# A change to a kernel

A Trainium2 kernel in raw Bass. Each change is traced through the code before it is run; then its result is given, and at the end why.

## The inputs

The reference program's inputs, by name, type and shape:

~~~text
L0_attn_hidden_states: float32 [2, 512, 256]
L0_attn_Wq: float32 [256, 2048]
L0_attn_Wk: float32 [256, 2048]
L0_attn_Wv: float32 [256, 2048]
L0_attn_Wo: float32 [2048, 256]
L0_attn_bo: float32 [256]
L0_ffn_router_w: float32 [256, 8]
L0_ffn_gate_w: float32 [8, 256, 256]
L0_ffn_up_w: float32 [8, 256, 256]
L0_ffn_down_w: float32 [8, 256, 256]
L0_ffn_shared_gate_w: float32 [256, 256]
L0_ffn_shared_up_w: float32 [256, 256]
L0_ffn_shared_down_w: float32 [256, 256]
L1_attn_Wqkv: float32 [256, 384]
L1_attn_bqkv: float32 [384]
L1_attn_Wo: float32 [256, 256]
L1_attn_bo: float32 [256]
L1_ffn_router_w: float32 [256, 8]
L1_ffn_gate_w: float32 [8, 256, 256]
L1_ffn_up_w: float32 [8, 256, 256]
L1_ffn_down_w: float32 [8, 256, 256]
L1_ffn_shared_gate_w: float32 [256, 256]
L1_ffn_shared_up_w: float32 [256, 256]
L1_ffn_shared_down_w: float32 [256, 256]
~~~

## The kernel

This version passes the check below. Parts that the changes do not touch are left out, as marked.

~~~python
from contextlib import ExitStack
import concourse.bass as bass
from concourse import mybir
F32 = mybir.dt.float32
F32R = mybir.dt.float32r
BF16 = mybir.dt.bfloat16
I32 = mybir.dt.int32
U32 = mybir.dt.uint32
ALU = mybir.AluOpType
ACT = mybir.ActivationFunctionType
AX = mybir.AxisListType
P = 128
B, S, D = 2, 512, 256
NT = B * S // P
TB = S // P
KC = D // P
# ... lines 17 to 36 left out
NQ, NKV, HD = 32, 8, 8
GH = NQ // NKV
QKV = HD * (NQ + 2 * NKV)
KEND = HD * (NQ + NKV)
HW = 32
NKT = B * NKV // GH
Q_AT, K_AT, LO_AT = (0, 1), (0, 2), (2, 1)
MAXAT, MAXN = 3 * HD, 3
# ... lines 45 to 50 stand in the diff
        def sem(name):
            return ctx.enter_context(nc.semaphore(name))
        def at(name, shape, dt, where):
            n = 1
            for d in shape[1:]:
                n *= d
            size = n * (2 if dt == BF16 else 4)
            t = nc.alloc_sbuf_tensor_at(name, shape, dt, offset=where[0])
            where[0] += (size + 31) // 32 * 32
            assert where[0] <= LIMIT, (name, where[0], LIMIT, here[0])
            return t
# ... lines 62 to 70 left out
        xT = at("xT", [P, KC, B * S], F32, here)
# ... lines 72 to 74 left out
        ones = at("ones", [P, P], F32, here)
# ... lines 76 to 132 left out
        l1 = [me[0]]
# ... lines 134 to 159 left out
        pr = [at(f"pr{i}", [P, GH, S], F32, l1) for i in range(3)]
        qkv = at("qkv", [P, NT, QKV], F32, l1)
        oT = at("oT", [P, S], F32, l1)
        kT = [at(f"kT{n}", [P, S], F32R, l1) for n in range(NKT)]
        l1[0] = max(l1[0], me[0])
# ... lines 165 to 173 stand in the diff
        mp = at("mp", [P, MAXN, TB * GH], BF16, l1)
        dn = at("dn", [P, TB, GH], F32, l1)
        qT1 = [at(f"qT1_{i}", [P, S], F32R, l1_in_y) for i in range(2)]
        qT2 = [at(f"qT2_{i}", [P, S], F32R, l1_in_y) for i in range(2)]
        psum = ctx.enter_context(nc.psum_tensor("psum", [P, 8 * 512], F32))
        ps = [psum[:, i * 512:(i + 1) * 512] for i in range(8)]
        sorted_x = [nc.dram_tensor(f"sorted_x{l}", [SORTED, D + 2], F32).ap() for l in range(2)]
        routed_y = [nc.dram_tensor(f"routed_y{l}", [SORTED + B * S, D], F32).ap() for l in range(2)]
        x_loaded = [sem(f"x_loaded{i}") for i in range(NT // 2)]
        small_loaded = sem("small_loaded")
        consts = sem("consts")
        const_casts = sem("const_casts")
        zeroed = sem("zeroed")
        var_ready, rstd_ready = ([sem(f"{n}_{of}") for of in "xy"] for n in ("var_ready", "rstd_ready"))
        dve_chain = sem("dve_chain")
        xn_ready = [sem(f"xn_ready{h_}") for h_ in range(2)]
        xT_made, xT_ready = sem("xT_made"), sem("xT_ready")
        numbered = sem("numbered")
        x_summed = sem("x_summed")
        last_summed = sem("last_summed")
        stored = sem("stored")
        w_loaded = {n: sem(f"w_loaded_{n}") for n in ("k", "q", "v", "o")}
        w_hi_ready, w_lo_ready = ({n: sem(f"w_{p}_{n}") for n in "kq"} for p in ("hi", "lo"))
        split_hi, split_lo, xT_lo_ready = sem("split_hi"), sem("split_lo"), sem("xT_lo_ready")
        product = sem("product")
        act_done, dve_done = sem("act_done"), sem("dve_done")
        ksum_ready = sem("ksum_ready")
        rec_zeroed = sem("rec_zeroed")
        rec_ready = sem("rec_ready")
        q_hi_ready, q_lo_ready = sem("q_hi_ready"), sem("q_lo_ready")
        out_done = sem("out_done")
        y_ready = sem("y_ready")
        pool_chain = sem("pool_chain")
        def per_layer(name):
            return [sem(f"{name}{l}") for l in range(2)]
# ... lines 209 to 215 left out
        xg_loaded = [[sem(f"xg_loaded{l}_{i}") for i in range(NXG)] for l in range(2)]
        xgT_made, xgT_ready = per_layer("xgT_made"), per_layer("xgT_ready")
        gu_made, silu_ready, h_ready = per_layer("gu_made"), per_layer("silu_ready"), per_layer("h_ready")
        hT_made, hT_ready = per_layer("hT_made"), per_layer("hT_ready")
        d_made, yr_ready = per_layer("d_made"), per_layer("yr_ready")
# ... lines 221 to 226 stand in the diff
        l1_loaded = sem("l1_loaded")
        turned = sem("turned")
        s1_made, max_read, max_ready = sem("s1_made"), sem("max_read"), sem("max_ready")
        s2_made, exp_ready = sem("s2_made"), sem("exp_ready")
# ... lines 231 to 237 stand in the diff
            nc.tensor.matmul(o, lhs[0], rhs[0], start=start, stop=False, **kw)
            nc.tensor.matmul(o, lhs[0], rhs[1], start=False, stop=False, **kw)
            return nc.tensor.matmul(o, lhs[1], rhs[0], start=False, stop=stop, **kw)
        HEAD = [("Q", 0, j) for j in range(2, CH)] + [("G", 0, c) for c in range(KC)]
# ... lines 242 to 263 left out
        def bank(s, n):
            return ps[PRODUCTS.index((s, n)) % BANKS]
        acc = [[ps[4 + 2 * b + i] for i in range(2)] for b in range(B)]
        def load(eng, dst, src, s):
            return eng.dma_start(dst, src).then_inc(s, 16)
        def sync_program(sp):
# ... lines 270 to 272 left out
            cols = {n: a[f"L0_attn_W{n}"].rearrange("(c p) n -> p c n", p=P) for n in "kqv"}
            rows = a["L0_attn_Wo"].rearrange("(j p) n -> p j n", p=P)
            stage = {"k": wk_f, "q": wq_f, "v": wv_f, "o": wo_f}
            for s in range(NS):
# ... lines 277 to 279 left out
                load(sp, stage["k"][:], cols["k"][:, :, s * SL:(s + 1) * SL], w_loaded["k"])
# ... lines 281 to 368 left out
        def gpsimd_program(pool):
# ... lines 370 to 375 left out
            def weight_lo(n, s):
                full, hi, lo = {"k": (wk_f, wk_hi, wk_lo), "q": (wq_f, wq_hi, wq_lo)}[n]
# ... lines 378 to 380 left out
                g.tensor_tensor(lo[:], full[:], hi[:].bitcast(F32), ALU.subtract).then_inc(w_lo_ready[n], 1)
            g.iota(row_base[:], pattern=[[REGION, E]], base=0, channel_multiplier=0,
                   allow_small_or_imprecise_dtypes=True).then_inc(consts, 1)
            g.memset(ones[:], 1.0).then_inc(consts, 1)
# ... lines 385 to 423 left out
        def pool_rstd(pool, of, p, half):
            sl = slice(half * TB, (half + 1) * TB)
# ... lines 426 to 432 left out
        def pool_l1(pool):
            g = nc.gpsimd
            g.memset(vals[:], 0.0).then_inc(l1_consts, 1)
            for b in range(B):
                g.memset(ks[b][:, :, :, MAXAT:HW], 0.0).then_inc(l1_consts, 1)
                g.memset(qs[b][:, :, :, MAXAT:HW], 0.0).then_inc(l1_consts, 1)
            pool.wait_ge(l1_consts, 5)
            for b in range(B):
                g.memset(ks[b][:, :, :, MAXAT:MAXAT + MAXN], 1.0).then_inc(l1_consts, 1)
            g.memset(vals[:, :, :, HD:HD + 1], 1.0).then_inc(l1_consts, 1)
        L1_CONSTS = 8
        def order_heads(pool):
            g = nc.gpsimd
            pool.wait_ge(l1_loaded, 48)
            rows = [(wqkv[:, c], wqkv_in[:, c]) for c in range(KC)] + [(bqkv[:], bqkv_in[:])]
            for to, src in rows:
                for s_ in range(2):
# ... lines 450 to 456 stand in the diff
            for half in range(2):
                sl = slice(half * TB, (half + 1) * TB)
                pool.wait_ge(split_hi, half + 1)
                g.tensor_tensor(xn_lo[:, sl], xn[:, sl], xn_hi[:, sl].bitcast(F32), ALU.subtract).then_inc(split_lo, 1)
# ... lines 461 to 466 left out
            for s in range(NS):
                for b in range(B):
                    pool.wait_ge(dve_done, dve_through(s, ("K", b, TB - 1)))
                    hi, lo = k_hi[b][:].bitcast(F32), k_lo[b][:].bitcast(F32)
# ... lines 471 to 474 left out
                    link(g.tensor_tensor(ksum_t[:], hi[:, 0:2], hi[:, 2:4], ALU.add))
                    link(g.tensor_tensor(ksum[b][:], lo[:, 0], lo[:, 1], ALU.add))
                    link(g.tensor_tensor(ksum_t[:, 1], ksum_t[:, 0], ksum_t[:, 1], ALU.add))
                    link(g.tensor_tensor(ksum_t[:, 0], lo[:, 2], lo[:, 3], ALU.add))
                    link(g.tensor_tensor(ksum_t[:, 0], ksum_t[:, 0], ksum[b][:], ALU.add))
                    g.tensor_tensor(ksum[b][:], ksum_t[:, 0], ksum_t[:, 1], ALU.add).then_inc(ksum_ready, 1)
# ... lines 481 to 483 left out
            for b in range(B):
                for j in range(CH):
# ... lines 486 to 488 left out
                    g.tensor_tensor(q_lo[b][:, j], q[b][:, j], q_hi[b][:, j].bitcast(F32),
                                    ALU.subtract).then_inc(q_lo_ready, 1)
        def pool_moe(pool, l):
# ... lines 492 to 496 left out
            for half in range(2):
                sl = slice(half * TB, (half + 1) * TB)
                pool.wait_ge(xn_ready[half], (2 * l + 2) * TB)
                pool.wait_ge(score_ready[l], half + 1)
                g.tensor_scalar(xn_id[:, sl, D + 1:D + 2], half_score[:, sl].unsqueeze(2), 0.5, 0.5, ALU.mult,
                                ALU.add).then_inc(score_put[l], 1)
# ... lines 503 to 516 left out
        def vector_program(dve):
# ... lines 518 to 523 left out
            def mark(ins):
                count[0] += 1
                ins.then_inc(dve_chain, 1)
            def settle():
# ... lines 528 to 530 left out
            v.tensor_reduce(pick_q[:], by_row[:, :, :, 0:2], AX.X, ALU.add).then_inc(const_casts, 1)
            v.tensor_reduce(lo_rows4[:], ident[:].rearrange("p (t r) -> p t r", t=TB)[:, :, NORMS:2 * NORMS], AX.X,
                            ALU.add).then_inc(const_casts, 1)
            dve.wait_ge(const_casts, 2)
            v.tensor_reduce(pick_row[:], pick_q[:], AX.X, ALU.add).then_inc(const_casts, 1)
            v.tensor_reduce(lo_rows[:], lo_rows4[:], AX.X, ALU.add).then_inc(const_casts, 1)
            dve.wait_ge(const_casts, 4)
            v.tensor_scalar(lo_sign[:], lo_rows[:], 2.0, -1.0, ALU.mult, ALU.add).then_inc(const_casts, 1)
# ... lines 539 to 541 left out
            def tile_stats(src, t):
                mark(v.bn_stats(stat[:, t, :], src[:, t, :]))
            def close_stats(of, half):
                settle()
                sl = slice(half * TB, (half + 1) * TB)
                for t in range(half * TB, (half + 1) * TB):
                    mark(v.bn_aggr(mv[:, t, :], stat[:, t, :]))
                settle()
                v.tensor_scalar(var[of][:, sl], mv[:, sl, 1], EPS, None, ALU.add).then_inc(var_ready[of], 1)
                v.tensor_scalar(nmean[of][:, sl], mv[:, sl, 0], -1.0, None, ALU.mult).then_inc(var_ready[of], 1)
            def y_tiles(p, tiles, make_y):
                for t in tiles:
                    make_y(t)
                for t in tiles:
# ... lines 556 to 558 left out
            def sum_x(p, half):
                sums_from[half] = count[0]
                dve.wait_ge(rstd_ready[1], 2 * (2 * p + half) + 1)
                if p:
                    dve.wait_ge(x_summed, (p - 1) * NT + (half + 1) * TB)
                for t in range(half * TB, (half + 1) * TB):
                    ins = v.scalar_tensor_tensor(x[:, t, :], y[:, t, :], rstd[1][:, t:t + 1], x[:, t, :],
                                                 ALU.mult, ALU.add)
                    if p == BLOCKS - 1:
# ... lines 568 to 577 stand in the diff
                stats_x(half)
            def normalise_x(p, half):
                dve.wait_ge(rstd_ready[0], 2 * (2 * p + half) + 1)
                for t in range(half * TB, (half + 1) * TB):
                    v.tensor_scalar(xn[:, t, :], x[:, t, :], mv[:, t, 0:1], rstd[0][:, t:t + 1], ALU.subtract,
                                    ALU.mult).then_inc(xn_ready[half], 1)
            def round_x(half):
                sl = slice(half * TB, (half + 1) * TB)
                dve.wait_ge(xn_ready[half], TB)
                v.tensor_copy(xn_hi[:, sl], xn[:, sl]).then_inc(split_hi, 1)
            def turn_lo(i):
                dve.wait_ge(xT_ready, i + 1)
                cols = slice(i * 256, (i + 1) * 256)
                v.tensor_tensor(xT_lo[:, :, cols], ps[4 + i][:].rearrange("p (c n) -> p c n", c=KC),
                                xT_hi[:, :, cols].bitcast(F32), ALU.subtract).then_inc(xT_lo_ready, 1)
            for half in range(2):
# ... lines 594 to 596 left out
                close_stats(0, half)
            dve.wait_ge(w_hi_ready["k"], 1)
            v.tensor_tensor(wk_lo[:], wk_f[:], wk_hi[:].bitcast(F32), ALU.subtract).then_inc(w_lo_ready["k"], 1)
# ... lines 600 to 603 left out
            def l0_y(t):
                dve.wait_ge(out_done, t // 2 + 1)
                v.tensor_tensor(y[:, t, :], acc[t // TB][t % TB // 2][:, t % 2 * D:(t % 2 + 1) * D], bo0[:],
                                ALU.add).then_inc(y_ready, 1)
            def first_batch(i):
                if i == 1:
                    dve.wait_ge(small_loaded, SMALL)
                    y_tiles(0, (0, 1), l0_y)
                elif i == 2:
                    y_tiles(0, (2, 3), l0_y)
                    close_stats(1, 0)
                elif i == 3:
                    close_x(0, 0)
            dve_l0(dve, link, mark, settle, first_batch)
            for pair in ((4, 5), (6, 7)):
                y_tiles(0, pair, l0_y)
            close_stats(1, 1)
            close_x(0, 1)
            moe_y = dve_moe(dve, link, 0, normalise_x)
            y_tiles(1, range(0, 2), moe_y)
            y_tiles(1, range(2, 4), moe_y)
            close_stats(1, 0)
            y_tiles(1, range(4, 6), moe_y)
# ... lines 627 to 634 stand in the diff
            close_stats(1, 1)
            close_x(2, 1)
            moe_y = dve_moe(dve, link, 1, normalise_x)
            for half in range(2):
                for t in range(half * TB, (half + 1) * TB, 2):
                    y_tiles(3, (t, t + 1), moe_y)
                close_stats(1, half)
            for half in range(2):
                sum_x(3, half)
        def dve_l0(dve, link, mark, settle, first_batch):
            v = nc.vector
            def q_low(s, b, j):
                dve.wait_ge(q_hi_ready, (s * B + b) * CH + j + 1)
                v.tensor_tensor(q_lo[b][:, j], q[b][:, j], q_hi[b][:, j].bitcast(F32), ALU.subtract).then_inc(q_lo_ready, 1)
            for s, n in BY_DVE:
                kind, b, i = n
                pt = bank(s, n)
                if (s, kind, b) == (0, "S", 0):
                    v.tensor_copy(pick_r[:].rearrange("p j (h c) -> p (j h) c", c=HC),
                                  pick_row[:].unsqueeze(2).to_broadcast([P, NORMS, HC])).then_inc(const_casts, 1)
# ... lines 655 to 661 left out
                if kind == "K":
                    if s:
                        dve.wait_ge(ksum_ready, (s - 1) * B + b + 1)
                    ins = v.scalar_tensor_tensor(k_lo[b][:, i], pt[:], 0.0, k_hi[b][:, i].bitcast(F32),
                                                 ALU.max, ALU.subtract)
                elif kind == "S":
                    sums = pt[:].rearrange("p (j m) -> p j m", j=CH)[:, :, 0:2]
                    for part in range(2):
                        ins = v.tensor_tensor(nk[b][:].rearrange("p (j m) -> p j m", j=CH)[:, :, part * NORMS:part * NORMS + 2], sums,
                                              same_head[:, 0:P:HC].unsqueeze(1).to_broadcast([P, CH, 2]), ALU.mult)
                        if part == 0:
                            mark(ins)
                elif kind == "KV":
                    for h in range(2):
                        rows = slice(h * HC, (h + 1) * HC)
# ... lines 677 to 680 left out
                elif kind == "N":
# ... lines 682 to 686 left out
                    for t in range(TB):
                        rows, cols = slice(t * 32, (t + 1) * 32), slice(t * P, (t + 1) * P)
                        v.scalar_tensor_tensor(rec2[b][rows, cols], rec[rows, :], lo_rows[rows, 0:1], rec_sgn[rows, :],
                                               ALU.mult, ALU.subtract).then_inc(rec_ready, 1)
                    continue
                elif kind == "KVO":
                    ins = v.tensor_tensor(kvo_lo[b][:, 2 * i:2 * i + 2], pt[:].rearrange("p (j m) -> p j m", j=2),
                                          kvo_hi[b][:, 2 * i:2 * i + 2].bitcast(F32), ALU.subtract)
                else:
                    ins = v.tensor_tensor(q[b][:, i], q[b][:, i], pt[:], ALU.mult)
# ... lines 697 to 704 left out
        def dve_moe(dve, link, l, normalise_x):
            v = nc.vector
            def gated(u):
# ... lines 708 to 712 left out
                if r is None:
                    ins = v.tensor_tensor(h[u % 2][:], sg[u % 2][:], up, ALU.mult)
                else:
                    ins = v.scalar_tensor_tensor(h[u % 2][:], up, xg[r % NXG][:, D + 1:D + 2], sg[u % 2][:], ALU.mult, ALU.mult)
                ins.then_inc(h_ready[l], 1)
            def take_down(u):
# ... lines 719 to 722 left out
                dst = y_shared[:, shared_tile(u), :] if r is None else yr[r % 4][:]
                v.tensor_copy(dst, ps[6 + u % 2][:, 0:D]).then_inc(yr_ready[l], 1)
            def complete(t):
                v.tensor_scalar(x[:, t, :], x[:, t, :], shift[1][:, t:t + 1], None, ALU.add).then_inc(x_summed, 1)
            def copy_logits(half):
                dve.wait_ge(logits_made[l], 2 * half + 1)
                v.tensor_copy(lgT[half][0:HC, :], ps[LOGIT_BANK[half]][0:HC, 0:2 * P]).then_inc(lgT_ready[l], 1)
# ... lines 730 to 758 left out
            v.tensor_copy(cnt[:], ps[RANK_BANK[1]][:, TB * E:(TB + 1) * E]).then_inc(rank_read[l], 1)
# ... lines 760 to 764 left out
            link(v.tensor_reduce(tiles_of[:], cmp[:], AX.X, ALU.add))
            link(v.tensor_tensor(cmp[:], up_to[:], tiles_of[:].unsqueeze(1).to_broadcast([P, E, E]), ALU.mult))
            link(v.tensor_reduce(tiles_end[:], cmp[:], AX.X, ALU.add))
            link(v.tensor_tensor(past[:], tile_no[:].unsqueeze(2).to_broadcast([P, 16, E]),
                                 tiles_end[:].unsqueeze(1).to_broadcast([P, 16, E]), ALU.is_ge))
            link(v.tensor_reduce(expert_f[:], past[:], AX.X, ALU.add))
            link(v.tensor_tensor(past[:], past[:], tiles_end[:].unsqueeze(1).to_broadcast([P, 16, E]), ALU.mult))
            link(v.tensor_reduce(first_tile[:], past[:], AX.X, ALU.max))
            link(v.tensor_tensor(row_f[:], tile_no[:], first_tile[:], ALU.subtract))
            link(v.scalar_tensor_tensor(row_f[:], expert_f[:], float(REGION // P), row_f[:], ALU.mult, ALU.add))
# ... lines 775 to 779 left out
            for i in range(3, NU + 1):
# ... lines 781 to 784 left out
                if NT <= i < 2 * NT:
                    complete(i - NT)
            dve.wait_ge(yr_ready[l], NU)
            def moe_y(t):
                if t % 2 == 0:
                    dve.wait_ge(gathered[l][t // 2], 16)
                v.tensor_tensor(y[:, t, :], y[:, t, :], y_shared[:, t, :], ALU.add).then_inc(y_ready, 1)
            return moe_y
        def scalar_program(act):
            def turn(p, i):
                act.wait_ge(xT_made, 4 * p + i + 1)
                cols = slice(i * 256, (i + 1) * 256)
                dst = xT_hi if p == 0 else xT
                nc.scalar.activation(dst[:, :, cols], ps[TURN_X[p][i]][:].rearrange("p (c n) -> p c n", c=KC),
                                     ACT.Copy).then_inc(xT_ready, 1)
            def weight_hi(n, s):
                full, hi = {"k": (wk_f, wk_hi), "q": (wq_f, wq_hi)}[n]
# ... lines 802 to 804 left out
                act.wait_ge(w_loaded[n], 16 * (s + 1))
                nc.scalar.activation(hi[:], full[:], ACT.Copy).then_inc(w_hi_ready[n], 1)
            def normalise(p, half):
                act.wait_ge(rstd_ready[0], 2 * (2 * p + half + 1))
# ... lines 809 to 816 stand in the diff
                    nc.scalar.activation(x[:, t, :], x[:, t, :], ACT.Identity,
                                         bias=shift[1][:, t:t + 1]).then_inc(x_summed, 1)
            normalise(0, 0)
            weight_hi("k", 0)
# ... lines 821 to 826 left out
            for s, n in PRODUCTS:
                kind, b, i = n
                pt = bank(s, n)
                if (s, n) in BY_ACT:
# ... lines 831 to 835 left out
                    elif kind == "G":
                        nc.scalar.activation(kx[:, i], pt[:], ACT.Copy).then_inc(act_done, 1)
# ... lines 838 to 841 left out
                    else:
                        nc.scalar.activation(kvo_hi[b][:, 2 * i:2 * i + 2],
                                             pt[:].rearrange("p (j m) -> p j m", j=2), ACT.Copy).then_inc(act_done, 1)
                elif kind == "BC":
                    act.wait_ge(dve_done, dve_through(s, n))
                    nc.scalar.activation(q_hi[b][:, i], q[b][:, i], ACT.Copy).then_inc(q_hi_ready, 1)
# ... lines 848 to 855 left out
            nc.scalar.activation(warm[:], ones[:, 0:1], ACT.Exp)
# ... lines 857 to 859 left out
            act_l1(act, normalise, turn, complete)
# ... lines 861 to 865 left out
        def act_moe(act, l, turn):
            def silu(u):
# ... lines 868 to 872 left out
                nc.scalar.activation(sg[u % 2][:], ps[2 + u % 2][:, 0:F], ACT.Silu, **kw).then_inc(silu_ready[l], 1)
            def copy_h(u):
# ... lines 875 to 877 left out
                nc.scalar.activation(hT[u % 2][:], ps[4 + u % 2][:, 0:F].rearrange("p (c n) -> p c n", c=FC),
                                     ACT.Copy).then_inc(hT_ready[l], 1)
            def copy_rows(r):
# ... lines 881 to 883 left out
                nc.scalar.activation(xgT[r % 2][:], ps[r % 2][:, 0:D].rearrange("p (c n) -> p c n", c=KC),
                                     ACT.Copy).then_inc(xgT_ready[l], 1)
# ... lines 886 to 890 left out
            nc.scalar.activation(lgT[0][0:HC, :], ps[LOGIT_BANK[0]][0:HC, 0:2 * P], ACT.Copy).then_inc(lgT_ready[l], 1)
# ... lines 892 to 914 left out
        def tensor_program(pe):
            mm = nc.tensor.matmul
            def turn_x(p, parts):
                if p == 0:
                    pe.wait_ge(consts, 4)
                for i in parts:
                    bank_no = TURN_X[p][i]
                    if bank_no in TURN_X[p][:i]:
                        pe.wait_ge(xT_ready, 4 * p + TURN_X[p].index(bank_no) + 1)
# ... lines 924 to 938 left out
        def keep_warm(n, bank_no):
            for _ in range(n):
                nc.tensor.matmul(ps[bank_no][:, 0:P], ident[:], ident[:], start=True, stop=True)
        def pe_l0(pe, turn_x):
            mm = nc.tensor.matmul
# ... lines 944 to 1027 left out
        def pe_moe(pe, l, turn_x):
            mm = nc.tensor.matmul
# ... lines 1030 to 1032 left out
            def logits(half):
                for j in (2 * half, 2 * half + 1):
                    pe.wait_ge(xT_ready, 4 * p + j + 1)
# ... lines 1036 to 1065 left out
            def gate_up(u):
# ... lines 1067 to 1069 left out
                if r is None:
# ... lines 1071 to 1075 left out
                    pe.wait_ge(xT_ready, 4 * p + t // 2 + 1)
# ... lines 1077 to 1101 left out
            def down(u):
# ... lines 1103 to 1108 left out
                for c in range(FC):
                    w = shared_d[:, c] if r is None else w_d[:, bass.ds(experts[r], 1), c, :]
                    last = mm(ps[6 + u % 2][:, 0:D], hT[u % 2][:, c], w, start=(c == 0), stop=(c == FC - 1))
# ... lines 1112 to 1141 left out
                    down(u)
        STEPS = NG * TB
        LAG = 6
        PROJ_AT = STEPS
# ... lines 1146 to 1151 stand in the diff
        def s2_no(d, j):
            return d * GH + HEADS2.index(j)
        def turns_at(c):
            if c % TB == 0:
# ... lines 1156 to 1163 left out
        END = STEPS + LAG + 3
# ... lines 1165 to 1171 left out
        for c_ in range(END):
            new = [x_ for x_ in turns_at(c_)]
            if c_ < STEPS:
                FOR_DVE += [("s1", c_ * GH + j) for j in range(GH)]
                FOR_DVE += [x_ for x_ in new if x_[0] == "o"]
            if c_ >= LAG:
                S2 = [("s2", s2_no(c_ - LAG, j)) for j in HEADS2] if c_ < STEPS + LAG else []
# ... lines 1179 to 1181 left out
        def bank_no(item):
# ... lines 1183 to 1186 left out
            return AV_BANK if item == FIRST[0] else TURN_BANK
        def s1_bank(c, j):
            return ps[bank_no(("s1", c * GH + j))]
        def s2_bank(d, j):
            return ps[bank_no(("s2", s2_no(d, j)))]
        def wait_bank(pe, item):
            ring, banks = (FOR_DVE, DVE_BANKS) if item in FOR_DVE else (FOR_ACT, ACT_BANKS)
            at_ = ring.index(item) - len(banks)
            if at_ < 0:
                return
            kind, n = ring[at_]
# ... lines 1198 to 1201 left out
            else:
                wait_read(pe, ring[at_])
        def wait_read(eng, what):
            if what[0] == "o":
                eng.wait_ge(att_ready, BY_READER["dve"].index(what) + 1)
            else:
                eng.wait_ge(turn_copied, BY_READER["act"].index(what) + 1)
        def heads_of(ap, d=HD):
            return ap.rearrange("p (h d) -> p h d", d=d)
        def places(tile, b, t, at_):
# ... lines 1212 to 1251 stand in the diff
                    nc.scalar.activation(oT[:], ps[AV_BANK], ACT.Copy).then_inc(oT_ready, 1)
                if d >= 3 and d < STEPS:
                    act.wait_ge(av_done, d - 2)
                for i, j in enumerate(HEADS2):
                    if i == 2:
                        for what in turns_at(c):
                            if what[0] != "o":
                                copy_turn(what)
# ... lines 1260 to 1265 stand in the diff
                                     ps[t][:, 0:D].rearrange("p (c n) -> p c n", c=KC), ACT.Copy).then_inc(att1_copied, 1)
        def pool_l1_loop(pool, link):
# ... lines 1268 to 1279 stand in the diff
                stack_hi(g, 1, t, "k").then_inc(k_hi_made[1], 1)
                stack_hi(g, 1, t, "q").then_inc(q_hi_made[1], 1)
                pool.wait_ge(k_hi_made[1], t + 1)
                stack_lo(g, 1, t, "k").then_inc(k_stacked[1], 1)
                pool.wait_ge(q_hi_made[1], t + 1)
                stack_lo(g, 1, t, "q").then_inc(q_stacked[1], 1)
            for n in range(NG):
# ... lines 1287 to 1290 left out
                bb, gg = n // NKV, n % NKV
                pool.wait_ge(max_read, (n + 1) * TB * GH)
# ... lines 1293 to 1295 left out
                link(g.tensor_tensor(low[0], m, mp[:, 0], ALU.subtract))
                link(g.tensor_copy(mp[:, 1], low[0]))
                link(g.tensor_tensor(low[1], low[0], mp[:, 1], ALU.subtract))
                link(g.tensor_copy(mp[:, 2], low[1]))
                g.tensor_copy(qs[bb][:, :, gg * GH:(gg + 1) * GH, MAXAT:MAXAT + MAXN],
                              mp[:].rearrange("p i (t h) -> p t h i", h=GH)).then_inc(max_ready, 1)
# ... lines 1302 to 1323 stand in the diff
                if kind == "o":
                    pe.wait_ge(oT_ready, i + 1)
# ... lines 1326 to 1332 stand in the diff
                    if kind == "o":
                        src = oT[:, t * P:(t + 1) * P]
                    elif kind == "k":
                        src = ks[b][:, t, GH * u:GH * (u + 1), :].rearrange("p h w -> p (h w)")
                    else:
                        src = qs[b][:, t, GH * u:GH * (u + 1), :].rearrange("p h w -> p (h w)")
                    last = nc.tensor.transpose(into[:, t * P:(t + 1) * P], src, ident[:])
                last.then_inc(turned, 1)
            def scores1(c, i):
                n, t = c // TB, c % TB
                if t == 0 and i == 0:
                    wait_read(pe, ("q1", n))
                    wait_read(pe, ("k", n // GH))
                for j in (2 * i, 2 * i + 1):
                    wait_bank(pe, ("s1", c * GH + j))
                    rows = slice(j * HW, (j + 1) * HW)
                    mm(s1_bank(c, j), qT1[n % 2][rows, t * P:(t + 1) * P], kT[n // GH][rows, :], start=True,
                       stop=True).then_inc(s1_made, 1)
            def scores2(d, i):
                n, kc = d // TB, d % TB
                if d == 0 and i == 0:
                    pe.wait_ge(qkv_ready, TB + 2)
                if kc == 0 and i == 0:
                    wait_read(pe, ("q2", n))
                for j in HEADS2[2 * i:2 * i + 2]:
                    wait_bank(pe, ("s2", s2_no(d, j)))
                    rows = slice(j * HW, (j + 1) * HW)
                    mm(s2_bank(d, j), kT[n // GH][rows, kc * P:(kc + 1) * P], qT2[n % 2][rows, :], start=True,
                       stop=True).then_inc(s2_made, 1)
            def weigh(d, half):
                n, kc = d // TB, d % TB
                pe.wait_ge(exp_ready, (d + 1) * GH)
                if half == 0 and kc == 0:
                    pe.wait_ge(vals_ready, n // NKV + 1)
                    if n == 0:
                        pe.wait_ge(qkv_ready, NT)
                    if n:
                        pe.wait_ge(oT_ready, n)
                cols = slice(half * S // 2, (half + 1) * S // 2)
                for j in range(GH):
                    last = mm(ps[AV_BANK][j * VW:(j + 1) * VW, cols], vals[:, n // NKV * TB + kc, n % NKV // GH * GH + j, :], pr[d % 3][:, j, cols],
# ... lines 1374 to 1376 left out
            def turn_att(t):
                if t < TB:
                    pe.wait_ge(att_ready, LATE_O)
                    pe.wait_ge(max_read, GH * STEPS)
                    if t >= 2:
                        pe.wait_ge(att0_copied, t - 1)
                    into = ps[t % 2]
                else:
                    pe.wait_ge(att_ready, NG)
                    into = ps[t]
# ... lines 1387 to 1389 left out
            def project(t):
# ... lines 1391 to 1397 left out
                        pe.wait_ge(y_ready, 2 * NT + TB)
                for c in range(KC):
                    last = mm(PROJ_BANK[t][:, 0:D], xT[:, c, t * P:(t + 1) * P], wo1[:, c],
                              start=(c == 0), stop=(c == KC - 1))
# ... lines 1402 to 1421 stand in the diff
                    weigh(d - 2, 0)
                for what in turns_at(c):
                    if what[0] != "o":
                        turn(what)
                if c < STEPS:
                    scores1(c, 1)
                for what in turns_at(c):
                    if what[0] == "o":
# ... lines 1430 to 1437 stand in the diff
                    project_qkv(TB + c - QKV_AT)
                if 0 <= d - 2 < STEPS:
                    if (d - 2) % TB == 0:
                        weigh(d - 2, 0)
# ... lines 1442 to 1444 left out
                if 1 <= c - PROJ_AT <= TB:
                    project(c - PROJ_AT - 1)
            keep_warm(4, SPARE)
            for t in range(TB, NT):
# ... lines 1449 to 1469 stand in the diff
                if t == 0 and j == 0 and n >= 2:
                    dve.wait_ge(max_ready, n - 1)
                v.tensor_reduce(mx[n % 2][:, t, j:j + 1], s1_bank(c, j), AX.X, ALU.max, negate=True).then_inc(max_read, 1)
            def outputs(n):
                b, half, h_ = n // NKV, n % NKV // GH, n % GH
                dve.wait_ge(turned, turn_no(("o", n)))
                o = ps[bank_no(("o", n))].rearrange("p (t h w) -> p t h w", t=TB, h=GH)
                link(v.reciprocal(dn[:], o[:, :, :, HD]))
                v.tensor_tensor(
                    xn[:, b * TB:(b + 1) * TB, :].rearrange("p t (s r h d) -> p t s r h d", s=2, r=GH, d=HD)[:, :, half, :, h_, :],
                    o[:, :, :, 0:HD], dn[:].unsqueeze(3).to_broadcast([P, TB, GH, HD]), ALU.mult).then_inc(att_ready, 1)
            def l1_y(t):
                dve.wait_ge(proj_made, t + 1)
                v.tensor_tensor(y[:, t, :], PROJ_BANK[t][:, 0:D], bo1[:], ALU.add).then_inc(y_ready, 1)
            def copy_att(t):
                dve.wait_ge(attT_made, t + 1)
                v.tensor_copy(xT[:, :, t * P:(t + 1) * P],
                              ps[t % 2][:, 0:D].rearrange("p (c n) -> p c n", c=KC)).then_inc(att0_copied, 1)
            for c in range(END):
                n = (c - 12) // TB if c % TB == 0 and c >= 12 else -1
# ... lines 1490 to 1497 stand in the diff
                    copy_att(c - PROJ_AT)
                if 1 <= c - PROJ_AT <= TB:
                    y_tiles(2, (c - PROJ_AT - 1,), l1_y)
                if c == PROJ_AT + TB:
                    close_stats(1, 0)
                if c == PROJ_AT + TB + 1:
                    sum_x(2, 0)
            return l1_y
        @block.sync
        def _(eng):
            sync_program(eng)
        @block.gpsimd
        def _(eng):
            gpsimd_program(eng)
        @block.vector
        def _(eng):
            vector_program(eng)
        @block.scalar
        def _(eng):
            scalar_program(eng)
        @block.tensor
        def _(eng):
            tensor_program(eng)
# ... lines 1521 to 1539 left out
~~~

## The check

Each version is built for the chip and then run in the instruction-level simulator with its race detector on. The run must end, and the outputs must be finite and agree with the reference within bounds. A version can fail by a data race, a semaphore race, a deadlock, NaN or inf, wrong values, a read of memory that it has not written, or a refusal by the build. The simulator fills memory that was never written with NaN and refuses most reads of bytes that still belong to an earlier tile.

## Change 1, to the kernel above

~~~diff
--- before.py
+++ after.py
@@ -45,6 +45,9 @@
 VW = 32
 NG = B * NKV
 SCALE = float(1.0 / HD ** 0.5)
+HALF = NQ * HD
+FH = 2 * GH
+FQ = FH * HD
 def build(nc, a, out):
     ctx = ExitStack()
     with ctx:
@@ -165,9 +168,9 @@
         qs = [at(f"qs{b}", [P, TB, NQ, HW], F32, l1) for b in range(B)]
         ks = [at(f"ks{b}", [P, TB, NKV, HW], F32, l1) for b in range(B)]
         vals = at("vals", [P, NT, NKV, VW], F32, l1)
-        bqkv, bqkv_in = (at(n, [P, QKV], F32, l1) for n in ("bqkv", "bqkv_in"))
+        bqkv, bqkv_in = (at(n, [P, w], F32, l1) for n, w in (("bqkv", 2 * HALF), ("bqkv_in", QKV)))
         wqkv_in = at("wqkv_in", [P, KC, QKV], F32, l1)
-        wqkv = at("wqkv", [P, KC, QKV], F32, l1)
+        wqkv = at("wqkv", [P, KC, 2 * HALF], F32, l1)
         wo1 = at("wo1", [P, KC, D], F32, l1)
         mx = [at(f"mx{i}", [P, TB, GH], F32, l1) for i in range(2)]
         mr = [at(f"mr{i}", [P, TB, GH], F32, l1) for i in range(2)]
@@ -221,6 +224,7 @@
         yr_stored = [[sem(f"yr_stored{l}_{i}") for i in range(4)] for l in range(2)]
         gathered = [[sem(f"gathered{l}_{t}") for t in range(0, NT, 2)] for l in range(2)]
         qkv_made, qkv_ready, turn_copied = (sem(n) for n in ("qkv_made", "qkv_ready", "turn_copied"))
+        rest_made, first_stacked, rest_hi = (sem(n) for n in ("rest_made", "first_stacked", "rest_hi"))
         k_hi_made, q_hi_made, k_stacked, q_stacked = (per_layer(n) for n in ("k_hi_made", "q_hi_made", "k_stacked", "q_stacked"))
         l1_consts, l1_ordered = sem("l1_consts"), sem("l1_ordered")
         vals_ready = sem("vals_ready")
@@ -231,7 +235,7 @@
         av_done, oT_ready, att_ready = sem("av_done"), sem("oT_ready"), sem("att_ready")
         attT_made, proj_made = sem("attT_made"), sem("proj_made")
         att0_copied, att1_copied = sem("att0_copied"), sem("att1_copied")
-        TURN_X = ((4, 5, 6, 7), (0, 1, 0, 1), (0, 1, 4, 6), (0, 1, 0, 1))
+        TURN_X = ((4, 5, 6, 7), (0, 1, 0, 1), (0, 1, 6, 7), (0, 1, 0, 1))
         LOGIT_BANK, RANK_BANK = (4, 7), (6, 1)
         block = ctx.enter_context(nc.Block())
         def split_mm(o, lhs, rhs, start, stop, **kw):
@@ -450,7 +454,7 @@
                     cols = slice(s_ * NQ // 2 * HD, (s_ + 1) * NQ // 2 * HD)
                     g.tensor_copy(to[:, cols].rearrange("p (h r d) -> p r h d", r=GH, d=HD),
                                   src[:, cols].rearrange("p (r h d) -> p r h d", r=GH, d=HD)).then_inc(l1_ordered, 1)
-                g.tensor_copy(to[:, NQ * HD:], src[:, NQ * HD:]).then_inc(l1_ordered, 1)
+                g.tensor_copy(to[:, HALF:QKV], src[:, HALF:]).then_inc(l1_ordered, 1)
         L1_ORDERED = 3 * (KC + 1)
         def pool_l0(pool, link, weight_lo):
             g = nc.gpsimd
@@ -568,10 +572,12 @@
                         ins.then_inc(last_summed, 1)
                     else:
                         mark(ins)
-            def stats_x(half):
+            def stats_x(half, between=None):
                 for i in range(TB):
                     dve.wait_ge(dve_chain, sums_from[half] + i + 1)
                     tile_stats(x, half * TB + i)
+                    if between:
+                        between(i)
                 close_stats(0, half)
             def close_x(p, half):
                 sum_x(p, half)
@@ -627,8 +633,8 @@
             close_x(1, 0)
             y_tiles(1, range(6, 8), moe_y)
             close_stats(1, 1)
-            close_x(1, 1)
-            l1_y = dve_l1(dve, link, mark, settle, y_tiles, close_stats, sum_x)
+            sum_x(1, 1)
+            l1_y = dve_l1(dve, link, mark, settle, y_tiles, close_stats, sum_x, stats_x)
             stats_x(0)
             for t in range(TB, NT):
                 y_tiles(2, (t,), l1_y)
@@ -809,8 +815,8 @@
                 for t in range(half * TB, (half + 1) * TB):
                     nc.scalar.activation(xn[:, t, :], x[:, t, :], ACT.Identity, bias=shift[0][:, t:t + 1],
                                          scale=rstd[0][:, t:t + 1]).then_inc(xn_ready[half], 1)
-            def complete(p):
-                for t in range(NT):
+            def complete(p, tiles=range(NT)):
+                for t in tiles:
                     if p == BLOCKS - 1:
                         act.wait_ge(last_summed, t + 1)
                         act.wait_ge(rstd_ready[1], 2 * (2 * p + t // TB + 1))
@@ -1146,6 +1152,7 @@
         PROJ_BANK = [ps[2]] * TB + [ps[i] for i in (2, 3, 5, 6)]
         QKV_BANK = (4, 5, 6, 7, 3, 4, 6, 6)
         QKV_AT = 3
+        REST_BANK = (3, 4, 3, 4)
         DVE_BANKS, ACT_BANKS = (0, 1, 2, 5), (3, 4, 7)
         HEADS2 = (2, 3, 0, 1)
         AV_BANK, TURN_BANK = 6, 7
@@ -1212,40 +1219,61 @@
             first, n = at_[0], 2 if at_ != LO_AT else 1
             step = at_[1] - at_[0] if n == 2 else 1
             return tile[b][:, t].rearrange("p h (n d) -> p h n d", d=HD)[:, :, first:first + (n - 1) * step + 1:step, :]
-        def stack_hi(eng, b, t, kind):
-            tile, n, at_, first = (qs, NQ, Q_AT, 0) if kind == "q" else (ks, NKV, K_AT, NQ * HD)
-            dst = places(tile, b, t, at_).bitcast(F32R)
-            src = heads_of(qkv[:, b * TB + t, first:first + n * HD]).unsqueeze(2).to_broadcast([P, n, 2, HD])
+        def stack_hi(eng, b, t, kind, heads=None, src=None):
+            tile, n, at_, first = (qs, NQ, Q_AT, 0) if kind == "q" else (ks, NKV, K_AT, HALF)
+            from_, to = heads or (0, n)
+            if src is None:
+                src = qkv[:, b * TB + t, first + from_ * HD:first + to * HD]
+            dst = places(tile, b, t, at_)[:, from_:to].bitcast(F32R)
+            src = heads_of(src).unsqueeze(2).to_broadcast([P, to - from_, 2, HD])
             if eng is nc.scalar:
                 return eng.activation(dst, src, ACT.Copy)
             return eng.tensor_copy(dst, src)
-        def stack_lo(eng, b, t, kind):
-            tile, n, first, hi, lo = (qs, NQ, 0, 0, 2) if kind == "q" else (ks, NKV, NQ * HD, 0, 1)
-            return eng.tensor_tensor(tile[b][:, t, :, lo * HD:(lo + 1) * HD],
-                                     heads_of(qkv[:, b * TB + t, first:first + n * HD]),
-                                     tile[b][:, t, :, hi * HD:(hi + 1) * HD], ALU.subtract)
+        def stack_lo(eng, b, t, kind, heads=None, src=None):
+            tile, n, first, hi, lo = (qs, NQ, 0, 0, 2) if kind == "q" else (ks, NKV, HALF, 0, 1)
+            from_, to = heads or (0, n)
+            if src is None:
+                src = qkv[:, b * TB + t, first + from_ * HD:first + to * HD]
+            return eng.tensor_tensor(tile[b][:, t, from_:to, lo * HD:(lo + 1) * HD], heads_of(src),
+                                     tile[b][:, t, from_:to, hi * HD:(hi + 1) * HD], ALU.subtract)
         def act_l1(act, normalise, turn_copy, complete):
             def copy_turn(what):
                 kind, n = what
                 act.wait_ge(turned, turn_no(what))
                 dst = kT[n] if kind == "k" else (qT1 if kind == "q1" else qT2)[n % 2]
                 nc.scalar.activation(dst[:], ps[bank_no(what)], ACT.Copy).then_inc(turn_copied, 1)
-            def hi_parts(b, t):
-                act.wait_ge(qkv_ready, b * TB + t + 1)
-                stack_hi(nc.scalar, b, t, "k").then_inc(k_hi_made[b], 1)
-                stack_hi(nc.scalar, b, t, "q").then_inc(q_hi_made[b], 1)
+            def first_hi(t):
+                first = ps[QKV_BANK[t]]
+                act.wait_ge(qkv_made, t + 1)
+                stack_hi(nc.scalar, 0, t, "k", (0, NKV), first[:, FQ:2 * FQ]).then_inc(k_hi_made[0], 1)
+                stack_hi(nc.scalar, 0, t, "q", (0, FH), first[:, 0:FQ]).then_inc(q_hi_made[0], 1)
+            def take_rest(t):
+                act.wait_ge(rest_made, t + 1)
+                nc.scalar.activation(qkv[:, t, FQ:FQ + HALF], ps[REST_BANK[t]][:, 0:HALF], ACT.Copy).then_inc(qkv_ready, 1)
+            def take(t):
+                act.wait_ge(qkv_made, t + 1)
+                nc.scalar.activation(qkv[:, t, :], ps[QKV_BANK[t]][:, 0:QKV], ACT.Copy).then_inc(qkv_ready, 1)
             act.wait_ge(l1_consts, L1_CONSTS)
             for t in range(TB):
-                hi_parts(0, t)
+                first_hi(t)
             for what in FIRST:
                 copy_turn(what)
+            take_rest(0)
             normalise(2, 1)
+            take_rest(1)
             for c in range(END):
                 d = c - LAG
+                if c == 1:
+                    take_rest(2)
                 if c == 2:
                     turn_copy(2, 2)
                     turn_copy(2, 3)
-                    complete(1)
+                if c == QKV_AT:
+                    take_rest(3)
+                if QKV_AT <= c < min(QKV_AT + TB, LAG):
+                    take(TB + c - QKV_AT)
+                    if c + 1 < QKV_AT + TB:
+                        complete(1, range(NT)[(c - QKV_AT) * NT // 3:(c + 1 - QKV_AT) * NT // 3])
                 n = (c - 12) // TB if c % TB == 0 and c >= 12 else -1
                 if 0 <= n < NG:
                     act.wait_ge(av_done, (n + 1) * TB)
@@ -1260,6 +1288,8 @@
                     if 0 <= d < STEPS:
                         act.wait_ge(s2_made, s2_no(d, j) + 1)
                         nc.scalar.activation(pr[d % 3][:, j], s2_bank(d, j), ACT.Exp, scale=SCALE).then_inc(exp_ready, 1)
+                if LAG <= c < QKV_AT + TB:
+                    take(TB + c - QKV_AT)
             for t in range(TB, NT):
                 act.wait_ge(attT_made, t + 1)
                 nc.scalar.activation(xT[:, :, t * P:(t + 1) * P],
@@ -1268,12 +1298,15 @@
             g = nc.gpsimd
             pool.wait_ge(l1_consts, L1_CONSTS)
             for t in range(TB):
-                pool.wait_ge(q_hi_made[0], t + 1)
-                stack_lo(g, 0, t, "q").then_inc(q_stacked[0], 1)
+                pool.wait_ge(qkv_ready, t + 1)
+                stack_hi(g, 0, t, "q", (FH, NQ)).then_inc(rest_hi, 1)
+                pool.wait_ge(rest_hi, t + 1)
+                stack_lo(g, 0, t, "q", (FH, NQ)).then_inc(q_stacked[0], 1)
             def values(b):
                 tiles = slice(b * TB, (b + 1) * TB)
+                cols = slice(KEND, QKV) if b else slice(HALF, KEND)
                 g.tensor_copy(vals[:, tiles, :, 0:HD],
-                              qkv[:, tiles, KEND:QKV].rearrange("p t (g d) -> p t g d", d=HD)).then_inc(vals_ready, 1)
+                              qkv[:, tiles, cols].rearrange("p t (g d) -> p t g d", d=HD)).then_inc(vals_ready, 1)
             values(0)
             def second_batch(t):
                 pool.wait_ge(qkv_ready, TB + t + 1)
@@ -1302,22 +1335,32 @@
         def pe_l1(pe, turn_x):
             mm = nc.tensor.matmul
             pe.wait_ge(l1_ordered, L1_ORDERED)
+            def with_bias(o, t, cols):
+                for c in range(KC):
+                    mm(o, xT[:, c, t * P:(t + 1) * P], cols(wqkv[:, c]), start=(c == 0), stop=False)
+                return mm(o, ones[0:1, :], cols(bqkv[0:1, :]), start=False, stop=True)
+            def project_first(t):
+                pe.wait_ge(xT_ready, 4 * 2 + t // 2 + 1)
+                with_bias(ps[QKV_BANK[t]][:, 0:2 * FQ], t,
+                          lambda w: w.rearrange("p (a n) -> p a n", a=2)[:, :, 0:FQ]).then_inc(qkv_made, 1)
+            def project_rest(t):
+                if t >= 2:
+                    pe.wait_ge(qkv_ready, t - 1)
+                with_bias(ps[REST_BANK[t]][:, 0:HALF - FQ], t, lambda w: w[:, FQ:HALF])
+                with_bias(ps[REST_BANK[t]][:, HALF - FQ:HALF], t, lambda w: w[:, KEND:QKV]).then_inc(rest_made, 1)
             def project_qkv(t):
                 pe.wait_ge(xT_ready, 4 * 2 + t // 2 + 1)
-                if t >= TB:
-                    pe.wait_ge(qkv_ready, t if t == NT - 1 else TB)
-                for c in range(KC):
-                    last = mm(ps[QKV_BANK[t]][:, 0:QKV], xT[:, c, t * P:(t + 1) * P], wqkv[:, c],
-                              start=(c == 0), stop=(c == KC - 1))
-                last.then_inc(qkv_made, 1)
+                pe.wait_ge(qkv_ready, t if t == NT - 1 else TB)
+                with_bias(ps[QKV_BANK[t]][:, 0:QKV], t, lambda w: w[:, 0:QKV]).then_inc(qkv_made, 1)
             def turn(what):
                 n = TURNS.index(what)
                 if what in FOR_DVE or what in FOR_ACT:
                     wait_bank(pe, what)
                 elif n >= 2:
                     wait_read(pe, TURNS[n - 1])
+                    pe.wait_ge(xT_ready, 4 * 2 + 4)
                 else:
-                    pe.wait_ge(qkv_ready, TB)
+                    pe.wait_ge(first_stacked, TB)
                 into = ps[bank_no(what)]
                 kind, i = what
                 b, u = divmod(i, 2 if kind == "k" else NKV)
@@ -1326,7 +1369,10 @@
                 elif kind == "k":
                     pe.wait_ge(k_stacked[b], TB)
                 else:
-                    pe.wait_ge(q_stacked[b], TB)
+                    if i * GH < FH:
+                        pe.wait_ge(first_stacked, TB)
+                    else:
+                        pe.wait_ge(q_stacked[b], TB)
                     if kind == "q2":
                         pe.wait_ge(max_ready, i + 1)
                 for t in range(TB):
@@ -1402,20 +1448,20 @@
                 last.then_inc(proj_made, 1)
             turn_x(2, range(2))
             for t in range(TB):
-                project_qkv(t)
-            pe.wait_ge(qkv_ready, TB)
-            keep_warm(3, 3)
+                project_first(t)
+            keep_warm(4, 3)
             turn(FIRST[0])
-            keep_warm(4, 3)
+            keep_warm(1, 3)
             turn(FIRST[1])
+            project_rest(0)
             for c in range(END):
                 d = c - LAG
                 if c == 2:
                     turn_x(2, range(2, 4))
                 if c < STEPS:
                     scores1(c, 0)
-                if c < QKV_AT:
-                    keep_warm(2, 3)
+                if c < 2:
+                    project_rest(c + 1)
                 if 0 <= d < STEPS:
                     scores2(d, 0)
                 if 0 <= d - 2 < STEPS and (d - 2) % TB:
@@ -1430,8 +1476,10 @@
                         if what[1] == NG - 1:
                             keep_warm(2, SPARE)
                         turn(what)
-                if c < QKV_AT:
-                    keep_warm(2, 3)
+                if c < 2:
+                    keep_warm(2, AV_BANK)
+                if c == 2:
+                    project_rest(3)
                 if 0 <= d < STEPS:
                     scores2(d, 1)
                 if QKV_AT <= c < QKV_AT + TB:
@@ -1449,21 +1497,16 @@
                 turn_att(t)
             for t in range(TB, NT):
                 project(t)
-        def dve_l1(dve, link, mark, settle, y_tiles, close_stats, sum_x):
+        def dve_l1(dve, link, mark, settle, y_tiles, close_stats, sum_x, stats_x):
             v = nc.vector
-            dve.wait_ge(l1_ordered, L1_ORDERED)
             dve.wait_ge(l1_consts, L1_CONSTS)
-            def take(t):
-                dve.wait_ge(qkv_made, t + 1)
-                v.tensor_tensor(qkv[:, t, :], ps[QKV_BANK[t]][:, 0:QKV], bqkv[:], ALU.add).then_inc(qkv_ready, 1)
-            def key_lo(t):
+            def first_low(t):
+                first = ps[QKV_BANK[t]]
                 dve.wait_ge(k_hi_made[0], t + 1)
-                stack_lo(v, 0, t, "k").then_inc(k_stacked[0], 1)
-            for t in range(TB):
-                take(t)
-                if t:
-                    key_lo(t - 1)
-            key_lo(TB - 1)
+                dve.wait_ge(q_hi_made[0], t + 1)
+                stack_lo(v, 0, t, "k", (0, NKV), first[:, FQ:2 * FQ]).then_inc(k_stacked[0], 1)
+                stack_lo(v, 0, t, "q", (0, FH), first[:, 0:FQ]).then_inc(first_stacked, 1)
+            stats_x(1, first_low)
             def maximum(c, j):
                 n, t = c // TB, c % TB
                 dve.wait_ge(s1_made, c * GH + j + 1)
@@ -1490,8 +1533,6 @@
                 if c < STEPS:
                     for j in range(GH):
                         maximum(c, j)
-                if QKV_AT <= c < QKV_AT + TB:
-                    take(TB + c - QKV_AT)
                 if 0 <= n < NG:
                     outputs(n)
                 if 0 <= c - PROJ_AT < TB:
~~~

### Trace

1. Hunks in order.
- Constants: HALF=256, FH=8, FQ=64.
- `bqkv` and `wqkv` widen from 384 to 512 columns.
- New semaphores: `rest_made`, `first_stacked`, `rest_hi`.
- `TURN_X[2]`: banks (4,6) become (6,7) for parts 2 and 3.
- `order_heads`: destination is now `to[:, HALF:QKV]`.
- `stats_x` gains `between`. `close_x(1,1)` becomes `sum_x(1,1)`, with the statistics moved into `dve_l1`.
- `complete` gains a tile list; `REST_BANK` is (3,4,3,4).
- `stack_hi`/`stack_lo` gain a head range and a source.
- ACT gains `first_hi`, `take_rest` and `take`; Pool stacks q heads 8 to 31 of batch 0.
- `values(0)` reads columns 256:320.
- PE gains `with_bias`, `project_first` and `project_rest`, with new waits in `turn` and moved `keep_warm`.
- DVE loses `take` and gains `first_low`.

2. Are unwritten columns of the wider tiles read? `order_heads` fills 0:128, 128:256 and 256:384. `project_first` views 512 as (2,256) and takes `0:FQ`, giving columns 0:64 and 256:320. `project_rest` reads 64:256 and 320:384; `project_qkv` reads 0:384. Columns 384:511 are never touched. Growth is 512 + 1024 bytes per partition; the full total cannot be formed.

3. Bias matmul: `ones[0:1, :]` by `bqkv[0:1, :]` contracts over one row and adds the bias on all 128 output partitions. `ones` was written under `consts`, which PE waited on in `turn_x(0)`; `pe.wait_ge(l1_ordered, L1_ORDERED)` covers `bqkv`. DVE no longer reads `bqkv`, so its removed `l1_ordered` wait has no remaining reader.

4. Two groups in one rest bank: columns 0:192 end with stop, then 192:256 begin with start. The Trainium skill's PSUM page says the first matmul clears written-bits, not data, over the bank. The first group is already finished, so nothing accumulates onto cleared bits.

5. Layout: `take_rest` copies 256 columns to `qkv[:, t, 64:320]`: q heads 8 to 31 at 64:256, v at 256:320. Pool's `(FH, NQ)` reads 64:256, and `values(0)` reads `slice(HALF, KEND)` = 256:320. Tiles 4 to 7 keep the full 384 layout, with k at 256 and v at 320.

6. The first tiles use banks 4,5,6,7. Do ACT and DVE read one bank together? `first_low(t)` waits `k_hi_made[0]` and `q_hi_made[0]` at t+1, so both ACT reads of that bank are over; ACT then reads the next bank. Each subtract has one PSUM input and one SBUF input. Both low parts precede `first_stacked` = t+1 on DVE's FIFO, and FIRST[0] waits both `first_stacked` 4 and `k_stacked` 4 before reusing bank 6.

7. Does moving the statistics close a cycle? `first_low` needs `qkv_made`, which needs `xT_ready` 9 and 10, from half 0 only. ACT then waits in `copy_turn`, which needs PE and DVE, not `pool_l1_loop`. DVE runs `close_stats(0, 1)` after `first_low(3)`, so `normalise(2, 1)` gets its variance without waiting on `qkv`. Pool's `qkv_ready` waits come in `pool_l1_loop`; where it is called relative to the rstd work is left out. The old order, statistics before `dve_l1`, agrees with rstd first.

8. qT1 lies over y. `sum_x(1,1)` marks its four sums; `stats_x` waits on each, i = 0 to 3, and only then does `first_low(3)` raise `first_stacked` to 4. PE's turn and ACT's copy follow that, so y reads precede qT1 writes. ACT's writes to `kT` and `qkv` hang on the same chain.

9. Rest banks. Rest 0 goes to bank 3 after `keep_warm`, on the same engine. Rest 1 goes to bank 4 at c=0, after the first tile there was released by `first_stacked`. Rest 2 waits `qkv_ready` 1 and rest 3 waits 2; these are ACT's takes of rest 0 and 1. `project_qkv(4)` and `(5)`, banks 3 and 4, wait for 4. Tile 6, bank 6, also needs `xT_ready` 12; tile 7, bank 6, needs `qkv_ready` 7. All increments are now ACT's, in FIFO order.

10. `keep_warm(2, AV_BANK)` writes bank 6 at c=0 and 1. Could ACT still be reading FIRST[0]? `scores1(0,0)` waits for the reads of q1 0 and k 0, so the copies have ended if FIRST holds those two; its definition is left out, but these are the two needed at c=0. The new `turn_x` parts at c=2 in banks 6 and 7 come after the same wait.

11. The new wait `pe.wait_ge(xT_ready, 4 * 2 + 4)` in `turn` for n>=2 would hang if such a turn came at c=0 or 1, since parts 2 and 3 are issued at the top of c=2. Does one? `turns_at` is mostly left out. q1 1 is needed at c=4 and q2 0 at c=6, after the maxima of c=3, so the printed uses leave room at c=2 and later. No printed line places one earlier.

12. ACT's blocking takes. At c=3, ACT waits for `project_qkv(4)`, issued at the end of PE's c=3. PE's work before it needs DVE maxima and earlier copies; only two turns in that one step would block, and the printed lines show none. `take_rest(3)` comes first, so qkv_ready 4 is reachable. At c=6, `take(7)` follows the exps, matching PE's `scores2` before `project_qkv(7)`. `scores2(0,0)` needs 6, supplied by takes at c=3 and 4. `weigh(0)` at c=8 waits for 8.

13. Head gating: q1 and q2 of items 0 and 1 cover heads 0 to 7 (`i * GH < FH`); later items wait on `q_stacked`. Pool waits `rest_hi` before subtracting. For batch 1, i>=8 takes the else branch.

14. `complete(1, ...)`: c=3,4,5 give tiles 0:2, 2:5, 5:8, all eight. `sum_x(2,0)` still waits on `x_summed` 12, much later. ACT's normalise reads of x are complete before: ACT's turns at c=2 wait `xT_made` 11 and 12, which PE raises only after its `xn_ready` waits.

15. Operand shape: out [128,128] with moving [128,2,64] has equal counts; the skill does not say how the builder compares them. The riskiest new access is the reuse of banks 6 and 7 at c=2, closed by `wait_read` in `scores1` and the `xT_ready` 12 waits. The remaining doubt is the hidden turn schedule and free SBUF. No fault follows from the printed lines, so a pass is forecast.

Verdict before the run: it passes the check (chance of passing: 75 in 100).

### Result

The version passed the check. It also gave the right result on a Trainium2 chip.

## Why change 1 passed

A near version failed with a data race:

~~~text
PsumBankConflict: PSUM bank conflict (core 0): DVE READ(psum) and the earlier Activation READ(psum) both use PSUM bank 4, partitions 0-31, and nothing orders them: the earlier instruction is Activation instruction #229 and engine DVE is only synchronized with Activation instructions through #228.
Prior Instruction I-3861 : ACT Activation out=[dt.float32r@qs0_180_set:[[4096, 128], [32, 8], [1, 16]]] in=[dt.float32@psum_set+2048:[[4096, 128], [8, 8], [0, 2], [1, 8]], 0, 1, 0] func=ActivationFunctionType.Copy  update:S[q_hi_made0]++1
[cut]
~~~

From that version to this one:

~~~diff
--- before.py
+++ after.py
@@ -236,5 +236,5 @@
         attT_made, proj_made = sem("attT_made"), sem("proj_made")
         att0_copied, att1_copied = sem("att0_copied"), sem("att1_copied")
-        TURN_X = ((4, 5, 6, 7), (0, 1, 0, 1), (0, 1, 4, 6), (0, 1, 0, 1))
+        TURN_X = ((4, 5, 6, 7), (0, 1, 0, 1), (0, 1, 6, 7), (0, 1, 0, 1))
         LOGIT_BANK, RANK_BANK = (4, 7), (6, 1)
         block = ctx.enter_context(nc.Block())
@@ -1271,5 +1271,5 @@
                 if c == QKV_AT:
                     take_rest(3)
-                if QKV_AT <= c < QKV_AT + TB:
+                if QKV_AT <= c < min(QKV_AT + TB, LAG):
                     take(TB + c - QKV_AT)
                     if c + 1 < QKV_AT + TB:
@@ -1289,4 +1289,6 @@
                         act.wait_ge(s2_made, s2_no(d, j) + 1)
                         nc.scalar.activation(pr[d % 3][:, j], s2_bank(d, j), ACT.Exp, scale=SCALE).then_inc(exp_ready, 1)
+                if LAG <= c < QKV_AT + TB:
+                    take(TB + c - QKV_AT)
             for t in range(TB, NT):
                 act.wait_ge(attT_made, t + 1)
@@ -1357,4 +1359,5 @@
                 elif n >= 2:
                     wait_read(pe, TURNS[n - 1])
+                    pe.wait_ge(xT_ready, 4 * 2 + 4)
                 else:
                     pe.wait_ge(first_stacked, TB)
@@ -1501,6 +1504,6 @@
                 first = ps[QKV_BANK[t]]
                 dve.wait_ge(k_hi_made[0], t + 1)
+                dve.wait_ge(q_hi_made[0], t + 1)
                 stack_lo(v, 0, t, "k", (0, NKV), first[:, FQ:2 * FQ]).then_inc(k_stacked[0], 1)
-                dve.wait_ge(q_hi_made[0], t + 1)
                 stack_lo(v, 0, t, "q", (0, FH), first[:, 0:FQ]).then_inc(first_stacked, 1)
             stats_x(1, first_low)
~~~

The pass could most easily have broken where ACT and DVE read one PSUM bank for the same tile. `first_hi(t)` issues two ACT reads of `ps[QKV_BANK[t]]`: k first, raising `k_hi_made[0]`, then q, raising `q_hi_made[0]`. `first_low(t)` reads the same bank on DVE. It is kept right by `dve.wait_ge(q_hi_made[0], t + 1)` standing above the k `stack_lo`, so both ACT reads are over before either DVE read. ACT's next tile uses another bank of 4, 5, 6, 7.

The near version put that wait below the k `stack_lo`. The message names ACT instruction #229, which updates `q_hi_made0`. Its input starts at element 2048, so bank 4 (2048/512), tile 0. DVE was synchronized only through #228, likely the k copy that raises `k_hi_made[0]`. The printed part does not name the DVE instruction; it is likely the k `stack_lo`.

The rule is the message's: both use one bank and partitions, and nothing orders them. That the columns differ does not help. The Trainium skill's PSUM page agrees: a ScalarE read against a VectorE read of one bank and quadrant collides, even at disjoint columns. The near version on a chip: not run.

The trace in hindsight. Step 6 decided it: it asked whether ACT and DVE read one bank together and closed the question with both waits at t+1, which the near version's message confirms. Step 15 named banks 6 and 7 as the riskiest reuse instead; the run shown broke on bank 4.

Left-out lines: step 6's `k_stacked` wait for FIRST[0] and step 10 rest on `FIRST`, steps 11 and 12 on `turns_at`, step 7 on the caller of `pool_l1_loop`. For this version the result settles the doubts on the turn schedule (no hang), SBUF space and the builder's acceptance of the [128,2,64] moving operand.

To carry over. When a change lets two engines read one PSUM bank and quadrant directly, check that the second engine's first read waits for the last of the other's reads of that bank and quadrant, not just for the one whose result it needs; reads at disjoint columns still conflict.
